# A change to a kernel

A Trainium2 kernel in raw Bass. Each change is traced through the code before it is run; then its result is given, and at the end why.

## The inputs

From the reference program:

~~~python
kernel_name = 'mk_flamingo_gated_d4_seqx_r4_a23e6f'
~~~

The reference program's inputs, by name, type and shape:

~~~text
x: float32 [8, 256, 256]
ctx_1024: float32 [8, 256, 256]
mask_BxS2_bf1: bool [8, 256]
g_xattn: float32 [4]
g_ffn: float32 [4]
L0_ffn_w_gate: float32 [704, 256]
L0_ffn_w_up: float32 [704, 256]
L0_ffn_w_down: float32 [256, 704]
L1_xattn_Wq: float32 [256, 1024]
L1_xattn_Wk: float32 [256, 1024]
L1_xattn_Wv: float32 [256, 1024]
L1_xattn_Wo: float32 [1024, 256]
L1_xattn_bo: float32 [256]
L1_ffn_gate_W: float32 [8, 256]
L1_ffn_w1_e: float32 [8, 256, 1024]
L1_ffn_w3_e: float32 [8, 256, 1024]
L1_ffn_w2_e: float32 [8, 1024, 256]
L1_ffn_w1_s: float32 [8, 256, 128]
L1_ffn_w3_s: float32 [8, 256, 128]
L1_ffn_w2_s: float32 [8, 128, 256]
L2_xattn_W_out: float32 [256, 256]
L2_xattn_b_out: float32 [256]
L2_ffn_w_gate: float32 [768, 256]
L2_ffn_w_up: float32 [768, 256]
L2_ffn_w_down: float32 [256, 768]
L3_ffn_w_gate: float32 [1024, 256]
L3_ffn_w_up: float32 [1024, 256]
L3_ffn_w_down: float32 [256, 1024]
~~~

## The kernel

This version passes the check below. Parts that the changes do not touch are left out, as marked.

~~~python
from contextlib import ExitStack
import concourse.bass as bass
from concourse import mybir
P = 128
F32 = mybir.dt.float32
F32R = mybir.dt.float32r
BF16 = mybir.dt.bfloat16
U32 = mybir.dt.uint32
I32 = mybir.dt.int32
U8 = mybir.dt.uint8
ALU = mybir.AluOpType
ACT = mybir.ActivationFunctionType
AX = mybir.AxisListType
B, S, D = 8, 256, 256
TILES = B * S // P
KD = D // P
# ... lines 17 to 20 left out
class Chain:
    def __init__(self, sem, per):
        self.sem, self.per = sem, per
    def turn(self, eng, n):
        self.eng, self.n, self.j = eng, n, 0
        return self
    def link(self, ins):
        ins.then_inc(self.sem, 1)
        self.j += 1
        assert self.j <= self.per
        self.eng.wait_ge(self.sem, self.n * self.per + self.j)
# ... lines 32 to 34 left out
    def sb(self, name, shape, dt=F32):
        return self.ctx.enter_context(self.nc.sbuf_tensor(name, shape, dt))
    def sem(self, name):
        return self.ctx.enter_context(self.nc.semaphore(name))
# ... lines 39 to 57 left out
    def sb(self, name, shape, dt=F32):
        return self.ctx.enter_context(self.nc.sbuf_tensor(f"{self.name}_{name}", shape, dt))
    def ps(self, name, shape, dt=F32):
        return self.ctx.enter_context(self.nc.psum_tensor(f"{self.name}_{name}", shape, dt))
    def sem(self, name):
        self.sems.append(self.nc.alloc_semaphore(f"{self.name}_{name}"))
        return self.sems[-1]
# ... lines 65 to 80 left out
    def turn(u, par):
        for lag, step in steps:
            if not isinstance(u, int) or 0 <= u - lag < n:
                step(u - lag, (par - lag) % 2)
    first = most + 2 + most % 2
# ... lines 86 to 100 left out
        self.core, self.nc = core, core.nc
# ... lines 102 to 108 left out
        self.done = st.sem("ln_done")
    def vector_stats(self, dve, t, par, x_done=None):
# ... lines 111 to 135 left out
def later(t):
    return not isinstance(t, int) or t >= 2
def transpose_weights(nc, pe, act, parts, ps, ident, ready, filled, copied):
    for g, (blocks, out) in enumerate(parts):
# ... lines 140 to 152 left out
        self.ps = [st.ps(f"{name}{k}", [P, 512]) for k in range(n)]
# ... lines 154 to 157 left out
        self.banks, self.eng = banks, eng
        self.base, self.count, self.pos = [0] * banks.n, [0] * banks.n, 0
# ... lines 160 to 165 left out
        for _ in range(uses):
# ... lines 167 to 173 left out
        use = self.use()
# ... lines 175 to 185 left out
        before = [b + c for b, c in zip(self.base, self.count)]
        self.base, self.count, self.pos = [i * e + b for e, b in zip(each, before)], [0] * self.banks.n, 0
# ... lines 188 to 193 left out
        st = Stage(nc, ctx, "load")
        norm = Norm(core, st)
        x_in, const_a, g_in = [st.sem(f"x_in{h}") for h in range(4)], st.sem("const_a"), st.sem("g_in")
        tanh_done = st.sem("tanh_done")
        graw = st.sb("graw", [P, 8])
        block = ctx.enter_context(nc.Block())
        @block.sync
        def _(sp):
            for h in range(4):
                q = TILES // 4
                sp.dma_start(core.x[:, h * q:(h + 1) * q, :],
                             ins["x"].rearrange("b (h p) d -> p (b h) d", p=P)[:, h * q:(h + 1) * q, :]
                             ).then_inc(x_in[h], 16)
        @block.scalar
        def _(act):
            act.dma_start(graw[:, 0:4], ins["g_xattn"].partition_broadcast(P)).then_inc(g_in, 16)
            act.dma_start(graw[:, 4:8], ins["g_ffn"].partition_broadcast(P)).then_inc(g_in, 16)
            act.wait_ge(g_in, 32)
            nc.scalar.activation(core.tg[:, :], graw[:, :], ACT.Tanh).then_inc(tanh_done, 1)
            act.wait_ge(tanh_done, 1)
        @block.gpsimd
        def _(pool):
            nc.gpsimd.memset(core.minus_half[:, :], -0.5).then_inc(const_a, 1)
            nc.gpsimd.memset(core.eps[:, :], LN_EPS)
            nc.gpsimd.memset(core.ident[:, :], 0.0).then_inc(const_a, 1)
            pool.wait_ge(const_a, 2)
            nc.gpsimd.affine_select(out=core.ident[:, :], in_=core.ident[:, :], compare_op=ALU.not_equal, fill=1.0,
                                    base=0, pattern=[[-1, P]], channel_multiplier=1).then_inc(const_a, 1)
            norm.gpsimd_all(pool)
# ... lines 223 to 250 left out
        st = Stage(nc, ctx, "fa")
# ... lines 252 to 268 left out
        block = ctx.enter_context(nc.Block())
# ... lines 270 to 272 left out
        def _(sp):
            load_batches(sp, core, ins, xs, xs_in, lambda e, n: e.wait_ge(scores, n),
                         cs, cs_in, lambda e, n: e.wait_ge(scores, n))
# ... lines 276 to 326 left out
        def _(pool):
            norm.gpsimd_all(pool)
# ... lines 329 to 360 left out
    def __init__(self, nc, st, name, width, bufs=2):
# ... lines 362 to 375 left out
        def blocks(ap):
            return ap.rearrange("p (b k) -> p b k", k=self.BLOCK)
# ... lines 378 to 393 left out
    def gpsimd(self, pool, n, par, dst, dst_free=None):
# ... lines 395 to 406 left out
def stage_fp4_ffn(nc, core, ins):
    tg = core.tg[:, 4:5]
    FF = ins["L0_ffn_w_gate"].shape[0]
# ... lines 410 to 422 left out
            ps = st.ps("ps", [P, 2, 4 * P])
# ... lines 424 to 438 left out
            def _(sp):
                for w, name in enumerate(("L0_ffn_w_gate", "L0_ffn_w_up")):
                    sp.dma_start(nat[:, w, 0:FT - 1, :], ins[name][0:FULL, :].rearrange("(r p) k -> p r k", p=P)
                                 ).then_inc(w_in[w], 16)
                    sp.dma_start(nat[0:FF - FULL, w, FT - 1, :], ins[name][FULL:FF, :]).then_inc(w_in[w], 16)
                sp.dma_start(natd[:, :, 0:FF], ins["L0_ffn_w_down"].rearrange("(r p) k -> p r k", p=P)
                             ).then_inc(w_in[2], 16)
# ... lines 446 to 456 left out
            def _(pool):
                nc.gpsimd.memset(nat[FF - FULL:P, :, FT - 1, :], 0.0).then_inc(padded, 1)
                pool.wait_ge(padded, 1)
                nc.gpsimd.memset(natdq[:, :, FF:FP], 0.0).then_inc(padded, 1)
                for w in range(2):
                    quant.gpsimd(pool, w, w, natq[:, w, :, :].rearrange("p r k -> p (r k)"))
                for r in range(2):
                    quantd.gpsimd(pool, r, r, natdq[:, r, 0:FF])
            @block.tensor
            def _(pe):
                pe.wait_ge(padded, 2)
                transpose_weights(nc, pe, None, parts, ps, core.ident[:, :], ready, filled, copied)
            @block.scalar
            def _(act):
                transpose_weights(nc, None, act, parts, ps, core.ident[:, :], ready, filled, copied)
# ... lines 472 to 587 left out
def stage_cross_attention(nc, core, ins):
    HEADS, DH = 16, 64
    INNER = HEADS * DH
    PAIRS = HEADS // 2
    GROUP = 4
# ... lines 593 to 597 left out
        st = Stage(nc, ctx, "ca")
# ... lines 599 to 625 left out
        block = ctx.enter_context(nc.Block())
# ... lines 627 to 863 left out
        def _(pool):
            nc.gpsimd.memset(qT[:, :, :, :], 0.0).then_inc(const, 1)
            pool.wait_ge(bias_ready, 1)
            with pool.Fori(0, TILES) as t:
                nc.gpsimd.tensor_tensor(core.x[:, t, :], core.x[:, t, :], bias[:, :], ALU.add).then_inc(bias_added, 1)
            norm.gpsimd_all(pool)
# ... lines 870 to 880 left out
        keep = Stage(nc, outer, "moe")
# ... lines 882 to 899 left out
            both = st.sb("both", [P, TILES, E], BF16)
            before = st.sb("before", [P, P], BF16)
# ... lines 902 to 1066 left out
def moe_experts(nc, core, ins, x_list, y_list, table, slot):
# ... lines 1068 to 1071 left out
    with ExitStack() as ctx:
        st = Stage(nc, ctx, "me")
# ... lines 1074 to 1086 left out
        y_ps, y_ready, y_out = st.sem("y_ps"), st.sem("y_ready"), st.sem("y_out")
        scattered = st.sem("scattered")
        block = ctx.enter_context(nc.Block())
        LAST = TILES * 3 + E
# ... lines 1091 to 1189 left out
            def store_y(t, turns):
                act.wait_ge(y_ready, turns)
                act.dma_start(y_tiles[:, t, :], y[:, :]).then_inc(y_out, 16)
# ... lines 1193 to 1224 left out
        def _(pool):
            for t in range(TILES):
                for j in range(slot.shape[2]):
                    nc.gpsimd.indirect_dma_start(
                        out=x_list, out_offset=bass.IndirectOffsetOnAxis(ap=slot[:, t, j:j + 1], axis=0),
                        in_=core.xn[:, t, :], in_offset=None).then_inc(scattered, 16)
            pool.wait_ge(scattered, 16 * slot.shape[1] * slot.shape[2])
# ... lines 1232 to 1234 left out
        st = Stage(nc, ctx, "mc")
# ... lines 1236 to 1240 left out
        block = ctx.enter_context(nc.Block())
        @block.sync
        def _(sp):
            sp.dma_start(shared[:, :, :], y_list[0:TILES * P, :].rearrange("(t p) d -> p t d", p=P)
                         ).then_inc(shared_in, 16)
# ... lines 1246 to 1277 left out
def stage_local_attention(nc, core, ins):
    HEADS, W = 16, 64
    DH = D // HEADS
    PAIRS = HEADS // 2
    PK = PAIRS // KD
    UNITS = S // W
# ... lines 1284 to 1286 left out
    with ExitStack() as ctx:
        st = Stage(nc, ctx, "la")
# ... lines 1289 to 1293 left out
        own = st.sb("own", [P, 8])
# ... lines 1295 to 1313 left out
        block = ctx.enter_context(nc.Block())
# ... lines 1315 to 1345 left out
        PER = (2 * UNITS, 2 * UNITS, UNITS, 4)
# ... lines 1347 to 1373 left out
        def _(pe):
# ... lines 1375 to 1409 left out
            def turn(b, par, nb):
# ... lines 1411 to 1449 left out
        def _(act):
# ... lines 1451 to 1472 left out
            def turn(b, par, nb):
# ... lines 1474 to 1538 left out
        def _(pool):
# ... lines 1540 to 1545 left out
            nc.gpsimd.affine_select(out=own[:, :], in_=own[:, :], compare_op=ALU.is_ge, fill=0.0, base=0,
                                    pattern=[[-DH, 8]], channel_multiplier=1).then_inc(const, 1)
            pool.wait_ge(const, 6)
            nc.gpsimd.affine_select(out=own[:, :], in_=own[:, :], compare_op=ALU.is_ge, fill=0.0, base=DH - 1,
                                    pattern=[[DH, 8]], channel_multiplier=-1).then_inc(const, 1)
            for h in range(2):
                pool.wait_ge(const, 7 + h)
                half = masks[h * W:(h + 1) * W, :, :, :]
                nc.gpsimd.affine_select(out=half, in_=half, compare_op=ALU.is_ge, fill=NEG, base=W,
                                        pattern=[[0, 2], [0, 4], [-1, P]], channel_multiplier=1).then_inc(const, 1)
# ... lines 1556 to 1564 left out
            def spread(b, par, nb):
# ... lines 1566 to 1589 left out
def stage_int_ffn(nc, core, ins):
    FF = ins["L2_ffn_w_gate"].shape[0]
# ... lines 1592 to 1594 left out
    with ExitStack() as outer:
        keep = Stage(nc, outer, "if")
# ... lines 1597 to 1601 left out
        with ExitStack() as ctx:
# ... lines 1603 to 1609 left out
            ps = st.ps("ps", [P, 2, 512])
# ... lines 1611 to 1626 left out
            def _(sp):
                for w, name in enumerate(("L2_ffn_w_gate", "L2_ffn_w_up", "L2_ffn_w_down")):
                    cols = ins[name].shape[1]
                    sp.dma_start(nat[w].rearrange("p (r k) -> p r k", k=cols),
                                 ins[name].rearrange("(r p) k -> p r k", p=P)).then_inc(w_in[w], 16)
            @block.vector
            def _(dve):
# ... lines 1634 to 1637 left out
                for w in range(3):
                    def blocks(ap):
                        return ap.rearrange("p (b k) -> p b k", k=BLOCK)
# ... lines 1641 to 1656 left out
            def _(pool):
                pool.wait_ge(x_max, 1)
                nc.gpsimd.partition_all_reduce(xall[:, :], xmax[:, :], P, bass.bass_isa.ReduceOp.max
                                               ).then_inc(x_all, 1)
            @block.tensor
            def _(pe):
                transpose_weights(nc, pe, None, parts, ps, core.ident[:, :], ready, filled, copied)
            @block.scalar
            def _(act):
                transpose_weights(nc, None, act, parts, ps, core.ident[:, :], ready, filled, copied)
# ... lines 1667 to 1669 left out
def int_gate_up(nc, core, wT, scal, gate, up):
    FF = gate.shape[2]
    HALF = FF // 2
    with ExitStack() as ctx:
        st = Stage(nc, ctx, "ig")
# ... lines 1675 to 1677 left out
        reach = st.sb("reach", [P, 2])
        ps_x = st.ps("ps_x", [P, 512])
        ps = [st.ps(f"ps{j}", [P, 512]) for j in range(4)]
# ... lines 1681 to 1683 left out
        maxed, merged, reached, ends = st.sem("maxed"), st.sem("merged"), st.sem("reached"), Chain(st.sem("ends"), 12)
        block = ctx.enter_context(nc.Block())
# ... lines 1686 to 1709 left out
        def _(act):
# ... lines 1711 to 1716 left out
            def keep(t, par):
# ... lines 1718 to 1725 left out
        def _(dve):
# ... lines 1727 to 1736 left out
            def maxima(t, par):
# ... lines 1738 to 1742 left out
                nc.vector.tensor_tensor(all_max[:, :], all_max[:, :], tile_max[:, par, :], ALU.max
                                        ).then_inc(merged, 1)
                dve.wait_ge(merged, t + 1)
# ... lines 1746 to 1754 left out
        def _(pool):
            pool.wait_ge(ends.sem, 1)
            nc.gpsimd.partition_all_reduce(reach[:, :], most[:, :], P, bass.bass_isa.ReduceOp.max).then_inc(reached, 1)
def int_gating(nc, core, scal, magic, gate, up):
    FF = gate.shape[2]
    SIG = 65536.0
    for phase in range(2):
        with ExitStack() as ctx:
            st = Stage(nc, ctx, f"ip{phase}")
            a, b, c, d, gi = (st.sb(n, [P, 2, FF]) for n in ("a", "b", "c", "d", "gi"))
            tile_max, all_max, reach = st.sb("tile_max", [P, 2]), st.sb("all_max", [P, 1]), st.sb("reach", [P, 1])
# ... lines 1766 to 1768 left out
            product, maxed, merged, reached = (st.sem(n) for n in ("product", "maxed", "merged", "reached"))
            ends = Chain(st.sem("ends"), 12)
# ... lines 1771 to 1773 left out
            def _(act):
                nc.scalar.preload_act_table(ACT.Sigmoid)
                def first(t, par):
# ... lines 1777 to 1794 left out
            def _(dve):
                nc.vector.memset(all_max[:, :], 0.0).then_inc(cleared, 1)
                dve.wait_ge(cleared, 1)
                def integers(t, par):
# ... lines 1799 to 1802 left out
                    if later(t):
                        dve.wait_ge(product, t - 1)
# ... lines 1805 to 1810 left out
                def sigmoid(t, par):
                    dve.wait_ge(sm_ready, t + 1)
                    if later(t):
                        dve.wait_ge(product, t - 1)
                    nc.vector.tensor_scalar(d[:, par, :], c[:, par, :], MAGIC, SIG - 1.0, ALU.subtract, ALU.min
                                            ).then_inc(si_ready, 1)
                def maxima(t, par):
                    dve.wait_ge(product, t + 1)
# ... lines 1819 to 1822 left out
                    nc.vector.tensor_tensor(all_max[:, :], all_max[:, :], tile_max[:, par:par + 1], ALU.max
                                            ).then_inc(merged, 1)
                    dve.wait_ge(merged, t + 1)
# ... lines 1826 to 1845 left out
            def _(pool):
                def body(t, par):
# ... lines 1848 to 1853 left out
                    nc.gpsimd.tensor_tensor(gate[:, t, :], gi[:, par, :], other, ALU.mult).then_inc(product, 1)
# ... lines 1855 to 1858 left out
def int_down(nc, core, tg, wdT, scal, magic, gate):
    FF = gate.shape[2]
    FT = FF // P
    with ExitStack() as ctx:
        st = Stage(nc, ctx, "id")
# ... lines 1864 to 1870 left out
        block = ctx.enter_context(nc.Block())
        @block.scalar
        def _(act):
# ... lines 1874 to 1878 left out
            def back(t, par):
                for c in range(2):
                    act.wait_ge(h_ps, 2 * t + c + 1)
                    if later(t):
                        act.wait_ge(out_ps, t - 1)
                    nc.scalar.activation(hT[:, par, 3 * c:3 * c + 3, :].rearrange("p k n -> p (k n)"),
                                         ps_h[c][:, 0:3 * P], ACT.Copy).then_inc(hT_ready, 1)
            schedule(act, TILES, ((0, front), (2, back)))
        @block.tensor
        def _(pe):
            def front(t, par):
                pe.wait_ge(h_ready, t + 1)
                if not isinstance(t, int) or t >= 1:
                    pe.wait_ge(hT_ready, 2 * t)
                for c in range(2):
                    for j in range(3):
                        f = 3 * c + j
                        last = nc.tensor.transpose(ps_h[c][:, j * P:(j + 1) * P], h[:, par, f * P:(f + 1) * P],
                                                   core.ident[:, :])
                    last.then_inc(h_ps, 1)
            def back(t, par):
                if later(t):
# ... lines 1901 to 1910 left out
        def _(dve):
            def front(t, par):
                dve.wait_ge(a_ready, t + 1)
                if later(t):
# ... lines 1915 to 1919 left out
                residual(nc, dve, core, scal[:, 16:17], ps_o[par][:, 0:D], t, x_done)
                norm.vector_stats(dve, t, par, x_done)
            schedule(dve, TILES, ((1, front), (3, back), (4, lambda t, par: norm.vector_apply(dve, t, par))))
        @block.gpsimd
# ... lines 1924 to 1947 stand in the diff
        xT, cT = st.sb("xT", [P, 2, KD, S]), st.sb("cT", [P, 2, KD, D])
        gs = st.sb("gs", [P, 2, 2, S])
        ps_x, ps_c, ps_p, ps_g = (st.ps(n, [P, 2, 2, S]) for n in ("ps_x", "ps_c", "ps_p", "ps_g"))
# ... lines 1951 to 1972 stand in the diff
                pe.wait_ge(xs_in[par], 16 * (b // 2 + 1))
                pe.wait_ge(cs_in[par], 16 * (b // 2 + 1))
                if later(b):
                    pe.wait_ge(xT_ready, b - 1)
                    pe.wait_ge(cT_ready, b - 1)
                for src, ps in ((xs, ps_x), (cs, ps_c)):
                    for kt in range(KD):
                        for h in range(2):
                            last = nc.tensor.transpose(ps[:, par, kt, h * P:(h + 1) * P],
                                                       src[:, par, h, kt * P:(kt + 1) * P], core.ident[:, :])
                last.then_inc(turned, 1)
            def back(b, par):
                pe.wait_ge(xT_ready, b + 1)
                pe.wait_ge(cT_ready, b + 1)
                if later(b):
# ... lines 1988 to 1994 left out
                last.then_inc(products, 1)
            pipeline(pe, B, front, back)
        @block.scalar
        def _(act):
            def front(b, par):
                act.wait_ge(turned, b + 1)
                if later(b):
                    act.wait_ge(products, b - 1)
                nc.scalar.activation(xT[:, par, :, :], ps_x[:, par, :, :], ACT.Copy).then_inc(xT_ready, 1)
            def back(b, par):
                act.wait_ge(products, b + 1)
                if later(b):
                    act.wait_ge(g_out[par], 16 * (b // 2))
                nc.scalar.activation(gs[:, par, :, :], ps_g[:, par, :, :], ACT.Copy, scale=LR).then_inc(gs_ready, 1)
            def store(b, par):
                act.wait_ge(gs_ready, b + 1)
                act.dma_start(gd[bass.ds(b, 1), 0:S * S].rearrange("o (h p t) -> p (o h) t", p=P, t=S),
                              gs[:, par, :, :]).then_inc(g_out[par], 16)
# ... lines 2013 to 2017 left out
        def _(dve):
            def front(b, par):
                dve.wait_ge(turned, b + 1)
                if later(b):
                    dve.wait_ge(products, b - 1)
                nc.vector.tensor_copy(cT[:, par, :, :], ps_c[:, par, :, :]).then_inc(cT_ready, 1)
            def back(b, par):
                dve.wait_ge(products, b + 1)
# ... lines 2026 to 2238 stand in the diff
        st = Stage(nc, ctx, "so")
        norm = Norm(core, st)
        ps = [st.ps(f"ps{j}", [P, 512]) for j in range(4)]
        y_ps, x_done = st.sem("y_ps"), st.sem("x_done")
        block = ctx.enter_context(nc.Block())
        @block.tensor
        def _(pe):
            for t in range(TILES):
                b, half = divmod(t, 2)
                if t >= 4:
                    pe.wait_ge(x_done, t - 3)
                for h in range(KD):
                    last = nc.tensor.transpose(ps[t % 4][:, h * P:(h + 1) * P],
                                               y_all[:, h, b, half * P:(half + 1) * P], core.ident[:, :])
                last.then_inc(y_ps, 1)
        @block.vector
        def _(dve):
# ... lines 2256 to 2262 left out
            with dve.Fori(0, TILES // 4 - 1) as i:
# ... lines 2264 to 2271 left out
        def _(pool):
            norm.gpsimd_all(pool)
def stage_bit_ffn(nc, core, ins):
    FF = ins["L3_ffn_w_gate"].shape[0]
# ... lines 2276 to 2278 left out
    with ExitStack() as outer:
        keep = Stage(nc, outer, "bf")
        wT = keep.sb("wT", [P, 2, KD, FF], BF16)
# ... lines 2282 to 2288 left out
        with ExitStack() as ctx:
# ... lines 2290 to 2292 left out
            part, total = st.sb("part", [P, 3]), st.sb("total", [P, 3])
            inv = st.sb("inv", [P, 3])
            ps = st.ps("ps", [P, 2, 2 * 512], BF16)
            w_in = [st.sem(f"w_in{w}") for w in range(3)]
            steps = Chain(st.sem("steps"), 40)
# ... lines 2298 to 2311 left out
            def _(sp):
                for w, name in enumerate(("L3_ffn_w_gate", "L3_ffn_w_up", "L3_ffn_w_down")):
                    cols = ins[name].shape[1]
                    sp.dma_start(nat[w][:, :].rearrange("p (r k) -> p r k", k=cols),
                                 ins[name].rearrange("(r p) k -> p r k", p=P)).then_inc(w_in[w], 16)
            @block.vector
            def _(dve):
# ... lines 2319 to 2321 left out
                nc.vector.tensor_copy(ident16[:, :], core.ident[:, :]).then_inc(ones_ready, 1)
# ... lines 2323 to 2342 left out
            def _(pool):
                pool.wait_ge(summed, 3)
                nc.gpsimd.partition_all_reduce(total[:, :], part[:, :], P, bass.bass_isa.ReduceOp.add
                                               ).then_inc(reduced, 1)
            @block.tensor
            def _(pe):
                pe.wait_ge(ones_ready, 3)
                transpose_weights(nc, pe, None, parts, ps, ident16[:, :], ready, filled, copied)
            @block.scalar
            def _(act):
                act.wait_ge(ones_ready, 3)
                for w in range(3):
                    act.wait_ge(clipped, w + 1)
                    nc.scalar.activation(tern[w][:, :], nat[w][:, :], ACT.Identity, bias=magic[:, 1:2]
                                         ).then_inc(tern_ready, 1)
                transpose_weights(nc, None, act, parts, ps, ident16[:, :], ready, filled, copied)
        bit_tiles(nc, core, wT, wdT, ident16, magic, xr, xs, wscale, c_up, c_out)
def bit_tiles(nc, core, wT, wdT, ident16, magic, xr, xs, wscale, c_up, c_out):
    FF = wT.shape[3]
# ... lines 2362 to 2364 left out
    with ExitStack() as ctx:
        st = Stage(nc, ctx, "bt")
# ... lines 2367 to 2369 left out
        hi = st.sb("hi", [P, 2, FF], BF16)
# ... lines 2371 to 2385 left out
        block = ctx.enter_context(nc.Block())
# ... lines 2387 to 2417 left out
        def _(pool):
            def body(t, par):
# ... lines 2420 to 2429 left out
        def _(dve):
# ... lines 2431 to 2436 left out
            def product(t, par):
# ... lines 2438 to 2463 left out
            def add(t, par):
# ... lines 2465 to 2505 left out
def build(nc, ins, out, stages=99):
    with ExitStack() as ctx:
        core = Core(nc, ctx)
        core.x = core.sb("x_res", [P, TILES, D])
        core.xn = core.sb("x_norm", [P, TILES, D])
        core.ident = core.sb("ident", [P, P])
        core.minus_half = core.sb("minus_half", [P, 1])
        core.eps = core.sb("eps", [P, 1])
        core.carrier = core.sb("carrier", [P, CARRIERS])
        core.tg = core.sb("tanh_g", [P, 8])
# ... lines 2516 to 2520 left out
        st = Stage(nc, ctx, "store")
        stored = st.sem("stored")
        block = ctx.enter_context(nc.Block())
        @block.sync
        def _(sp):
            sp.dma_start(out.rearrange("b (h p) d -> p (b h) d", p=P), core.x[:, :, :]).then_inc(stored, 16)
            sp.wait_ge(stored, 16)
# ... lines 2528 to 2548 left out
~~~

## The check

Each version is built for the chip and then run in the instruction-level simulator with its race detector on. The run must end, and the outputs must be finite and agree with the reference within bounds. A version can fail by a data race, a semaphore race, a deadlock, NaN or inf, wrong values, a read of memory that it has not written, or a refusal by the build. The simulator fills memory that was never written with NaN and refuses most reads of bytes that still belong to an earlier tile.

## Change 1, to the kernel above

~~~diff
--- before.py
+++ after.py
@@ -1924,24 +1924,23 @@
         def _(pool):
             norm.gpsimd_all(pool)
 def stage_scan(nc, core, ins):
-    TB = 16
-    NBLK = S // TB
+    TB, TG = 16, 4
+    NBLK, NG = S // TB, S // TG
     LR = 1.0 / D
-    GROUP = TB * B
-    assert GROUP == P
-    ROW = TB * S + TB
-    gd = nc.dram_tensor("scan_g", [B, NBLK * ROW], F32, kind="Internal").ap()
-    gdiag = nc.dram_tensor("scan_g_diag", [NBLK, B, TB, TB], F32, kind="Internal").ap()
+    ROW = TG * S + TG
+    PAIRS = NBLK * (NBLK + 1) // 2
+    gd = nc.dram_tensor("scan_g", [B, NG * ROW], F32, kind="Internal").ap()
+    band = nc.dram_tensor("scan_g_band", [NG, B, TG, 2 * TG], F32, kind="Internal").ap()
     with ExitStack() as outer:
         keep = Stage(nc, outer, "sc")
         p0 = keep.sb("p0", [P, KD, B, S])
-        gp = keep.sb("gp", [P, NBLK, S])
+        gm = keep.sb("gm", [P, PAIRS, B, TB])
         y_all = keep.sb("y_all", [P, KD, B, S])
-        scan_products(nc, core, ins, gd, gdiag, p0, gp, LR, TB)
-        scan_steps(nc, core, gdiag, p0, gp, y_all, LR, TB)
+        scan_products(nc, core, ins, gd, band, p0, gm, LR, TG)
+        scan_steps(nc, core, gd, band, p0, gm, y_all, LR, TB, TG)
         scan_output(nc, core, y_all)
-def scan_products(nc, core, ins, gd, gdiag, p0, gp, LR, TB):
-    NBLK = S // TB
+def scan_products(nc, core, ins, gd, band, p0, gm, LR, TG):
+    NG = S // TG
     with ExitStack() as ctx:
         st = Stage(nc, ctx, "sp")
         xs, cs = st.sb("xs", [P, 2, 2, D]), st.sb("cs", [P, 2, 2, D])
@@ -1951,22 +1950,22 @@
         xs_in, cs_in, g_out = [[st.sem(f"{n}{j}") for j in range(2)] for n in ("xs_in", "cs_in", "g_out")]
         turned, xT_ready, cT_ready, products, p0_ready, gs_ready = (st.sem(n) for n in (
             "turned", "xT_ready", "cT_ready", "products", "p0_ready", "gs_ready"))
-        diag_out, gp_in = st.sem("diag_out"), st.sem("gp_in")
+        band_out, gm_clear = st.sem("band_out"), st.sem("gm_clear")
         block = ctx.enter_context(nc.Block())
         @block.sync
         def _(sp):
             load_batches(sp, core, ins, xs, xs_in, lambda e, n: e.wait_ge(turned, n),
                          cs, cs_in, lambda e, n: e.wait_ge(turned, n))
-            for par in range(2):
-                sp.wait_ge(g_out[par], 16 * B // 2)
             for b in range(B):
-                rows = gd[b, :].rearrange("(k r) -> k r", k=NBLK)[:, 0:TB * S].rearrange("k (s t) -> k s t", t=S)
-                sp.dma_start(gdiag[:, b, :, :], rows[:, :, 0:TB]).then_inc(diag_out, 16)
-            for b in range(B):
-                sp.dma_start(gp[b * TB:(b + 1) * TB, :, :],
-                             gd[b, 0:S * S].rearrange("(k s t) -> s k t", s=TB, t=S)).then_inc(gp_in, 16)
-            sp.wait_ge(diag_out, 16 * B)
-            sp.wait_ge(gp_in, 16 * B)
+                sp.wait_ge(g_out[b % 2], 16 * (b // 2 + 1))
+                rows = gd[b, :].rearrange("(n r) -> n r", n=NG)[:, 0:TG * S].rearrange("n (i t) -> n i t", t=S)
+                sp.dma_start(band[0:NG - 1, b, :, :], rows[0:NG - 1, :, 0:2 * TG]).then_inc(band_out, 16)
+                sp.dma_start(band[NG - 1, b, :, 0:TG], rows[NG - 1, :, 0:TG]).then_inc(band_out, 16)
+            sp.wait_ge(band_out, 2 * 16 * B)
+        @block.gpsimd
+        def _(pool):
+            nc.gpsimd.memset(gm[:, :, :, :], 0.0).then_inc(gm_clear, 1)
+            pool.wait_ge(gm_clear, 1)
         @block.tensor
         def _(pe):
             def front(b, par):
@@ -2026,213 +2025,214 @@
                 nc.vector.tensor_scalar(p0[:, :, bass.ds(b, 1), :].rearrange("p h o t -> p (h o) t"),
                                         ps_p[:, par, :, :], 1.0, None, ALU.mult).then_inc(p0_ready, 1)
             pipeline(dve, B, front, back)
-def scan_steps(nc, core, gdiag, p0, gp, y_all, LR, TB):
-    NBLK = S // TB
-    EARLY = TB - 4
+def scan_steps(nc, core, gd, band, p0, gm, y_all, LR, TB, TG):
+    NBLK, NG = S // TB, S // TG
+    PER = TB // TG
     C = KD * B
+    SENT = NG - 2
+    SPLIT = (0, 1, 2)
     with ExitStack() as ctx:
         st = Stage(nc, ctx, "ss")
-        g = st.sb("g", [P, 2, B, TB, TB])
-        mask = st.sb("mask", [P, B])
-        gm = st.sb("gm", [P, 2, NBLK, B, TB])
-        v = st.sb("v", [P, C, TB])
-        y = st.sb("y", [P, 2, C, TB])
-        nq = st.sb("nq", [P, C, TB])
-        part = st.sb("part", [P, 2, C])
-        adds = st.sb("adds", [P, 2, C, TB])
-        left = st.sb("left", [P, C, TB])
-        a = st.sb("a", [P, C, TB + 1])
-        ra = st.sb("ra", [P, C, TB])
-        z = st.sb("z", [P, C, TB])
+        gb = st.sb("gb", [P, 2, PER, B, TG, 2 * TG])
+        v = st.sb("v", [P, C, S])
+        nq = st.sb("nq", [P, 2, C])
+        adds = st.sb("adds", [P, 2, C, 2 * TG])
+        left = st.sb("left", [P, 2, C, 2 * TG])
+        far = st.sb("far", [P, C, TG])
+        az = st.sb("az", [P, 2, C, 1 + TG])
+        ra = st.sb("ra", [P, C])
+        z = st.sb("z", [P, 2, KD, TG, B])
         zT = st.sb("zT", [P, NBLK, KD, P])
-        ps_z = [st.ps(f"ps_z{h}", [P, 512]) for h in range(KD)]
+        ps_z = [st.ps(f"ps_z{j}", [P, 512]) for j in range(2)]
         acc = [st.ps(f"acc{j}", [P, KD, 512]) for j in range(2)]
-        mask_steps = Chain(st.sem("mask_steps"), 3)
-        g_in = [st.sem(f"g_in{j}") for j in range(2)]
-        gm_ready, acc_ready, z_ps, zT_ready, z_early, z_ready = (st.sem(n) for n in (
-            "gm_ready", "acc_ready", "z_ps", "zT_ready", "z_early", "z_ready"))
-        v_ready, v_all, y_ready, y_stored = (st.sem(n) for n in ("v_ready", "v_all", "y_ready", "y_stored"))
-        adds_ready, ra_ready = st.sem("adds_ready"), st.sem("ra_ready")
+        gb_in = [st.sem(f"gb_in{j}") for j in range(2)]
+        gm_in = [st.sem(f"gm_in{n}") for n in range(NBLK)]
+        v_ready, y_ready, yz_ready, z_ready = (st.sem(n) for n in ("v_ready", "y_ready", "yz_ready", "z_ready"))
+        z_ps, zT_ready, acc_ready, merged = (st.sem(n) for n in ("z_ps", "zT_ready", "acc_ready", "merged"))
         own = st.sem("own")
-        OWN = 4 * (TB - 1) + 2 + 2 * (TB - 2) + 2
         block = ctx.enter_context(nc.Block())
-        def blocks(eng, body):
-            body(0, 0)
-            body(1, 1)
-            with eng.Fori(0, NBLK // 2 - 2) as i:
-                body(2 * i + 2, 0)
-                body(2 * i + 3, 1)
-            body(NBLK - 2, 0)
-            body(NBLK - 1, 1)
-        def is_last(k):
-            return isinstance(k, int) and k == NBLK - 1
         def by_batch(ap):
             return ap.rearrange("p (h b) -> p h b", b=B) if len(ap.shape) == 2 else ap.rearrange(
                 "p (h b) t -> p h b t", b=B)
+        def pair(n, k):
+            return n * (n + 1) // 2 + k
         @block.sync
         def _(sp):
-            def body(k, par):
-                if later(k):
-                    sp.wait_ge(v_ready, TB * (k - 1))
-                sp.dma_start(g[:, par, :, :, :].rearrange("p b s t -> p (b s t)"),
-                             gdiag.rearrange("k b s t -> k (b s t)")[bass.ds(k, 1), :].rearrange("o n -> (o n)")
-                             .partition_broadcast(P)).then_inc(g_in[par], 16)
-            blocks(sp, body)
+            def load_band(k):
+                groups = band.rearrange("n b i c -> n (b i c)")
+                full = PER if k < NBLK - 1 else PER - 1
+                sp.dma_start(gb[:, k % 2, 0:full, :, :, :].rearrange("p g b i c -> p (g b i c)"),
+                             groups[PER * k:PER * k + full, :].rearrange("n r -> (n r)").partition_broadcast(P)
+                             ).then_inc(gb_in[k % 2], 16)
+                if full < PER:
+                    sp.dma_start(gb[:, k % 2, full, :, :, 0:TG],
+                                 band[NG - 1, :, :, 0:TG].partition_broadcast(P)).then_inc(gb_in[k % 2], 16)
+            def load_gm(n):
+                for b in range(B):
+                    rows = gd[b, 0:S * S].rearrange("(k s t) -> s k t", s=TB, t=S)
+                    sp.dma_start(gm[b:P:B, pair(n, 0):pair(n, n) + 1, b, :],
+                                 rows[:, 0:n + 1, TB * n:TB * (n + 1)]).then_inc(gm_in[n], 16)
+            load_band(0)
+            load_gm(0)
+            load_band(1)
+            load_gm(1)
+            for k in range(2, NBLK):
+                load_gm(k)
+                sp.wait_ge(v_ready, TB * (k - 1) + 1)
+                load_band(k)
         @block.scalar
         def _(act):
             nc.scalar.preload_act_table(ACT.Sigmoid)
-            def body(k, par):
-                if later(k):
-                    act.wait_ge(y_stored, k - 1)
-                for j in range(TB):
-                    act.wait_ge(v_ready, TB * k + j + 1)
-                    nc.scalar.activation(y[:, par, :, j], v[:, :, j], ACT.Sigmoid).then_inc(y_ready, 1)
-            blocks(act, body)
+            for t in range(S):
+                m, i = divmod(t, TG)
+                act.wait_ge(v_ready, t + 1)
+                nc.scalar.activation(y_all[:, :, :, t], by_batch(v[:, :, t]), ACT.Sigmoid).then_inc(y_ready, 1)
+                if m < SENT:
+                    if i == 0 and m >= 2:
+                        act.wait_ge(z_ready, m - 1)
+                    nc.scalar.activation(az[:, m % 2, :, 1 + i], v[:, :, t], ACT.Sigmoid).then_inc(yz_ready, 1)
+                if i == 1 and 0 < m <= SENT:
+                    k, g = divmod(m - 1, PER)
+                    rows = slice(32 * g, 32 * (g + 1))
+                    act.wait_ge(z_ps, m)
+                    nc.scalar.activation(zT[rows, k, :, :].rearrange("p h n -> p (h n)"),
+                                         ps_z[(m - 1) % 2][rows, 0:KD * P], ACT.Copy).then_inc(zT_ready, 1)
         @block.vector
         def _(dve):
             count = [0]
-            def step(k, ins):
+            def step(ins):
                 ins.then_inc(own, 1)
                 count[0] += 1
-                return OWN * k + count[0]
-            def result(k):
-                dve.wait_ge(own, OWN * k + count[0])
-            def first_v(k, par):
-                for lo, hi, done in ((0, 2, v_ready), (2, TB, v_all)):
-                    if isinstance(k, int) and k == 0:
-                        ins = nc.vector.tensor_copy(by_batch(v[:, :, :])[:, :, :, lo:hi], p0[:, :, :, lo:hi])
+                return count[0]
+            def product(out, t, c0, c1):
+                m, i = divmod(t, TG)
+                k, g = divmod(m, PER)
+                return nc.vector.tensor_tensor(
+                    by_batch(out), gb[:, k % 2, g, :, i, c0:c1].unsqueeze(1).broadcast_to([P, KD, B, c1 - c0]),
+                    y_all[:, :, :, t:t + 1].broadcast_to([P, KD, B, c1 - c0]), ALU.mult)
+            def decayed(out, t, src, n):
+                return nc.vector.scalar_tensor_tensor(
+                    out, nq[:, t % 2, :].unsqueeze(2).broadcast_to([P, C, n]), 1.0, src, ALU.add, ALU.mult)
+            def token(t):
+                m, i = divmod(t, TG)
+                behind = TG - 1 - i
+                reach = behind if m == NG - 1 else behind + TG
+                old = behind if i == 0 else reach
+                yt = y_all[:, :, :, t]
+                if t % TB == 0:
+                    k = t // TB
+                    dve.wait_ge(gb_in[k % 2], 16 * (k // 2 + 1) + (16 if k == NBLK - 1 else 0))
+                dve.wait_ge(y_ready, t + 1)
+                if reach == 0:
+                    return
+                nq_done = step(nc.vector.scalar_tensor_tensor(by_batch(nq[:, t % 2, :]), yt, -LR, yt,
+                                                              ALU.mult, ALU.mult))
+                adds_done = step(product(adds[:, t % 2, :, 0:old], t, i + 1, i + 1 + old))
+                first = 1 if i in SPLIT else old
+                dve.wait_ge(own, nq_done)
+                left_done = step(decayed(left[:, t % 2, :, 0:first], t, v[:, :, t + 1:t + 1 + first], first))
+                if m < NG - 1:
+                    if i == 0:
+                        a_done = step(decayed(az[:, m % 2, :, 0:1], t, az[:, 1 - m % 2, :, 0:1], 1))
                     else:
-                        ins = nc.vector.tensor_tensor(
-                            by_batch(v[:, :, :])[:, :, :, lo:hi],
-                            acc[par][:, :, 0:P].rearrange("p h (b t) -> p h b t", b=B)[:, :, :, lo:hi],
-                            by_batch(a[:, :, 0:1]).broadcast_to([P, KD, B, hi - lo]), ALU.mult)
-                    ins.then_inc(done, 1)
-            def weigh(k, par, lo, hi):
-                return nc.vector.tensor_tensor(z[:, :, lo:hi], y[:, par, :, lo:hi], ra[:, :, lo:hi], ALU.mult)
-            def token(k, par, j):
-                yj = y[:, par, :, j]
-                dve.wait_ge(y_ready, TB * k + j + 1)
-                step(k, nc.vector.scalar_tensor_tensor(nq[:, :, j], yj, -LR, yj, ALU.mult, ALU.mult))
-                nq_done = OWN * k + count[0]
-                if j < TB - 1:
-                    step(k, nc.vector.tensor_tensor(by_batch(part[:, 0, :]),
-                                                    g[:, par, :, j, j + 1].unsqueeze(1).broadcast_to([P, KD, B]),
-                                                    by_batch(yj), ALU.mult))
-                dve.wait_ge(own, nq_done)
-                if j < TB - 1:
-                    left_done = step(k, nc.vector.scalar_tensor_tensor(part[:, 1, :], nq[:, :, j], 1.0,
-                                                                       v[:, :, j + 1], ALU.add, ALU.mult))
-                step(k, nc.vector.scalar_tensor_tensor(a[:, :, j + 1], nq[:, :, j], 1.0, a[:, :, j],
-                                                       ALU.add, ALU.mult))
-                if j < TB - 1:
+                        n = 1 + i if m < SENT else 1
+                        if n > 1:
+                            dve.wait_ge(yz_ready, t)
+                        a_done = step(decayed(az[:, m % 2, :, 0:n], t, az[:, m % 2, :, 0:n], n))
+                dve.wait_ge(own, left_done)
+                nc.vector.tensor_tensor(v[:, :, t + 1:t + 1 + first], adds[:, t % 2, :, 0:first],
+                                        left[:, t % 2, :, 0:first], ALU.add).then_inc(v_ready, 1)
+                if old > first:
+                    left_done = step(decayed(left[:, t % 2, :, first:old], t, v[:, :, t + 1 + first:t + 1 + old],
+                                             old - first))
+                if i == 2 and m < NG - 1:
+                    c0 = (m + 1) % PER * TG
+                    if m == 0:
+                        past = p0[:, :, :, TG:2 * TG]
+                    else:
+                        past = acc[(m + 1) // PER % 2][:, :, 0:P].rearrange("p h (b t) -> p h b t", b=B)[
+                            :, :, :, c0:c0 + TG]
+                        dve.wait_ge(acc_ready, m)
+                    dve.wait_ge(own, a_done)
+                    nc.vector.tensor_tensor(by_batch(far[:, :, :]), past,
+                                            by_batch(az[:, m % 2, :, 0:1]).broadcast_to([P, KD, B, TG]), ALU.mult
+                                            ).then_inc(merged, 1)
+                if old > first:
                     dve.wait_ge(own, left_done)
-                    nc.vector.tensor_tensor(v[:, :, j + 1], part[:, 0, :], part[:, 1, :], ALU.add
-                                            ).then_inc(v_ready, 1)
-                rest = TB - (j + 2)
-                if rest > 0:
-                    if j == 0:
-                        dve.wait_ge(v_all, k + 1)
-                    dve.wait_ge(adds_ready, (TB - 2) * k + j + 1)
-                    step(k, nc.vector.scalar_tensor_tensor(
-                        left[:, :, 0:rest], nq[:, :, j:j + 1].broadcast_to([P, C, rest]), 1.0,
-                        v[:, :, j + 2:TB], ALU.add, ALU.mult))
-                    result(k)
-                    step(k, nc.vector.tensor_tensor(v[:, :, j + 2:TB], left[:, :, 0:rest],
-                                                    adds[:, j % 2, :, 0:rest], ALU.add))
-                if j == EARLY and not is_last(k):
-                    nc.vector.reciprocal(ra[:, :, 0:EARLY], a[:, :, 1:EARLY + 1]).then_inc(ra_ready, 1)
-            def body(k, par):
-                count[0] = 0
-                if isinstance(k, int) and k == 0:
-                    nc.vector.memset(a[:, :, 0:1], 1.0)
-                else:
-                    dve.wait_ge(acc_ready, k)
-                first_v(k, par)
-                dve.wait_ge(g_in[par], 16 * (k // 2 + 1))
-                dve.wait_ge(v_ready, TB * k + 1)
-                for j in range(TB):
-                    token(k, par, j)
-                if not is_last(k):
-                    result(k)
-                    n = step(k, nc.vector.reciprocal(ra[:, :, EARLY:TB], a[:, :, EARLY + 1:TB + 1]))
-                    step(k, nc.vector.tensor_copy(a[:, :, 0], a[:, :, TB]))
-                    dve.wait_ge(own, n)
-                    weigh(k, par, EARLY, TB).then_inc(z_ready, 1)
-                    assert count[0] == OWN, count
-                    result(k)
-                    for h in range(KD):
-                        dve.wait_ge(z_ps, KD * k + h + 1)
-                        nc.vector.tensor_scalar(zT[:, bass.ds(k, 1), h, :].rearrange("p o n -> p (o n)"),
-                                                ps_z[h][:, 0:P], 1.0, None, ALU.mult).then_inc(zT_ready, 1)
-            blocks(dve, body)
-        @block.gpsimd
-        def _(pool):
-            link = mask_steps.turn(pool, 0).link
-            link(nc.gpsimd.memset(mask[:, :], 1.0))
-            link(nc.gpsimd.affine_select(out=mask[:, :], in_=mask[:, :], compare_op=ALU.is_ge, fill=0.0, base=0,
-                                         pattern=[[-TB, B]], channel_multiplier=1))
-            link(nc.gpsimd.affine_select(out=mask[:, :], in_=mask[:, :], compare_op=ALU.is_ge, fill=0.0,
-                                         base=TB - 1, pattern=[[TB, B]], channel_multiplier=-1))
-            SLICES = 8
-            def spread(k, par, s0, n):
-                return nc.gpsimd.tensor_tensor(
-                    gm[:, par, s0:s0 + n, :, :],
-                    gp[:, s0:s0 + n, bass.ds(TB * k, TB)].unsqueeze(2).broadcast_to([P, n, B, TB]),
-                    mask[:, :].unsqueeze(1).unsqueeze(3).broadcast_to([P, n, B, TB]), ALU.mult)
-            def store_y(k, par):
-                nc.gpsimd.tensor_copy(y_all[:, :, :, bass.ds(TB * k, TB)].rearrange("p h b t -> p (h b) t"),
-                                      y[:, par, :, :]).then_inc(y_stored, 1)
-            def body(k, par):
-                for j in range(TB - 2):
-                    rest = TB - (j + 2)
-                    pool.wait_ge(y_ready, TB * k + j + 1)
-                    if j == 0:
-                        pool.wait_ge(g_in[par], 16 * (k // 2 + 1))
-                    nc.gpsimd.tensor_tensor(by_batch(adds[:, j % 2, :, :])[:, :, :, 0:rest],
-                                            g[:, par, :, j, j + 2:TB].unsqueeze(1).broadcast_to([P, KD, B, rest]),
-                                            by_batch(y[:, par, :, j:j + 1]).broadcast_to([P, KD, B, rest]), ALU.mult
-                                            ).then_inc(adds_ready, 1)
-                    n = j - (TB - 2 - SLICES)
-                    if n >= 0 and not (isinstance(k, int) and k + 2 >= NBLK):
-                        last = spread(k + 2, par, n * NBLK // SLICES, NBLK // SLICES)
-                        if n == SLICES - 1:
-                            last.then_inc(gm_ready, 1)
-                    if j == 4 and not (isinstance(k, int) and k == 0):
-                        store_y(k - 1, 1 - par)
-                    if j == EARLY and not is_last(k):
-                        pool.wait_ge(ra_ready, k + 1)
-                        nc.gpsimd.tensor_tensor(z[:, :, 0:EARLY], y[:, par, :, 0:EARLY], ra[:, :, 0:EARLY], ALU.mult
-                                                ).then_inc(z_early, 1)
-            spread(1, 1, 0, 1).then_inc(gm_ready, 1)
-            blocks(pool, body)
-            pool.wait_ge(y_ready, S)
-            store_y(NBLK - 1, 1)
+                    rest_done = step(nc.vector.tensor_tensor(v[:, :, t + 1 + first:t + 1 + old],
+                                                             adds[:, t % 2, :, first:old],
+                                                             left[:, t % 2, :, first:old], ALU.add))
+                if i == 0 and m < NG - 1:
+                    step(product(v[:, :, TG * (m + 1):TG * (m + 2)], t, TG, 2 * TG))
+                if i == 2 and m < NG - 1:
+                    dve.wait_ge(own, rest_done)
+                    dve.wait_ge(merged, m + 1)
+                    cols = v[:, :, TG * (m + 1):TG * (m + 2)]
+                    step(nc.vector.tensor_tensor(cols, cols, far[:, :, :], ALU.add))
+                if i == TG - 1 and m < SENT:
+                    dve.wait_ge(own, a_done)
+                    ra_done = step(nc.vector.reciprocal(ra[:, :], az[:, m % 2, :, 0]))
+                    dve.wait_ge(own, ra_done)
+                    dve.wait_ge(yz_ready, t + 1)
+                    if m >= 2:
+                        dve.wait_ge(z_ps, m - 1)
+                    nc.vector.tensor_tensor(z[:, m % 2, :, :, :].rearrange("p h i b -> p h b i"),
+                                            by_batch(az[:, m % 2, :, 1:1 + TG]),
+                                            by_batch(ra[:, :].unsqueeze(2)).broadcast_to([P, KD, B, TG]), ALU.mult
+                                            ).then_inc(z_ready, 1)
+            step(nc.vector.memset(az[:, 1, :, 0:1], 1.0))
+            nc.vector.tensor_copy(by_batch(v[:, :, 0:TG]), p0[:, :, :, 0:TG]).then_inc(v_ready, 1)
+            for t in range(S):
+                token(t)
         @block.tensor
         def _(pe):
-            for n in range(1, NBLK):
-                par = n % 2
-                def products(s, h):
-                    return nc.tensor.matmul(acc[par][:, h, 0:P], zT[:, s, h, :],
-                                            gm[:, par, s, :, :].rearrange("p b t -> p (b t)"),
-                                            start=False, stop=(s == n - 1))
-                if n >= 3:
-                    pe.wait_ge(v_all, n - 1)
+            def start_block(n):
                 for h in range(KD):
-                    nc.tensor.matmul(acc[par][:, h, 0:P], core.ident[:, :], p0[:, h, :, TB * n:TB * (n + 1)],
-                                     start=True, stop=False)
-                pe.wait_ge(gm_ready, n)
-                for s in range(n - 1):
-                    for h in range(KD):
-                        products(s, h)
-                pe.wait_ge(z_early, n)
-                pe.wait_ge(z_ready, n)
+                    nc.tensor.matmul(acc[n % 2][:, h, 0:P], core.ident[:, :], p0[:, h, :, TB * n:TB * (n + 1)],
+                                     start=True, stop=True, skip_group_check=True)
+            def whole(n, k):
                 for h in range(KD):
-                    nc.tensor.transpose(ps_z[h][:, 0:P], z[:, h * B:(h + 1) * B, :].rearrange("p b t -> p (b t)"),
-                                        core.ident[:, :]).then_inc(z_ps, 1)
+                    nc.tensor.matmul(acc[n % 2][:, h, 0:P], zT[:, k, h, :],
+                                     gm[:, pair(n, k), :, :].rearrange("p b t -> p (b t)"),
+                                     start=False, stop=True, skip_group_check=True)
+            def group(n, m, c0):
+                k, g = divmod(m, PER)
+                rows = slice(32 * g, 32 * (g + 1))
                 for h in range(KD):
-                    pe.wait_ge(zT_ready, KD * (n - 1) + h + 1)
-                    last = products(n - 1, h)
-                last.then_inc(acc_ready, 1)
+                    last = nc.tensor.matmul(
+                        acc[n % 2][:, h, 0:P].rearrange("p (b t) -> p b t", b=B)[:, :, c0:TB],
+                        zT[rows, k, h, :], gm[rows, pair(n, k), :, c0:TB],
+                        start=False, stop=True, skip_group_check=True)
+                return last
+            pe.wait_ge(gm_in[0], 16 * B)
+            start_block(0)
+            pe.wait_ge(gm_in[1], 16 * B)
+            start_block(1)
+            for m in range(SENT):
+                k, g = divmod(m, PER)
+                rows = slice(32 * g, 32 * (g + 1))
+                pe.wait_ge(z_ready, m + 1)
+                if m >= 2:
+                    pe.wait_ge(zT_ready, m - 1)
+                for h in range(KD):
+                    last = nc.tensor.matmul(ps_z[m % 2][rows, h * P:(h + 1) * P],
+                                            z[:, m % 2, h, :, :].rearrange("p i b -> p (i b)"), core.ident[:, :],
+                                            start=True, stop=True)
+                last.then_inc(z_ps, 1)
+                pe.wait_ge(zT_ready, m + 1)
+                if g < 2:
+                    group(k, m, TG * (g + 2)).then_inc(acc_ready, 1)
+                else:
+                    group(k + 1, m, 0).then_inc(acc_ready, 1)
+                if k + 1 < NBLK and g < 2:
+                    group(k + 1, m, 0)
+                    for s in range(k * (g + 1) // 3, k * (g + 2) // 3):
+                        whole(k + 1, s)
+                if k + 2 < NBLK and g == PER - 1:
+                    pe.wait_ge(gm_in[k + 2], 16 * B)
+                    start_block(k + 2)
+                    for s in range((k + 1) // 3):
+                        whole(k + 2, s)
 def scan_output(nc, core, y_all):
     tg = core.tg[:, 3:4]
     with ExitStack() as ctx:
~~~

### Trace

1. Hunks in order.
- `stage_scan`: `TG=4`, `NG=64`, `ROW=1028`, `PAIRS=136`; `gdiag` becomes `band`, and `gp` becomes `gm` [128,136,8,16].
- `scan_products`: `sp` copies `band` per batch; `pool` clears `gm`; semaphores `band_out`, `gm_clear`.
- `scan_steps`: new `gb`, `v` over all of S, `az`, `far`, `z`; banks `ps_z` (2) and `acc` (4); semaphores `gb_in`, `gm_in`, `yz_ready`, `merged` and others; all five streams rewritten, gpsimd removed.

2. Space. `gm` is 17408*4 = 68 KiB and `p0`, `y_all` are 16 each, so 100 KiB. `core.x`, `core.xn` and `ident` add 32.5. `scan_steps` adds `gb` 8, `v` 16, `zT` 16 and about 4 of small tensors, so about 177 KiB. The Trainium skill's SBUF page gives about 208 usable. PSUM uses six banks.

3. Is `band` the right slice? Element n*1028 + i*256 + c equals (4n+i)*256 + 4n+c, so it is G[4n+i, 4n+c]. The furthest read, n=63 with i=3, c=3, is 64764+771 = 65535, the last stored element. For n=63 only columns 0:4 are copied, and `load_band(15)` loads three full groups plus `0:TG` of the fourth, so the unwritten half is never read. Token 252 has `reach = behind` = 3 and touches c=1..3. Each batch copy waits `g_out[b % 2]` at 16*(b//2+1); stores of one parity are serialised by `back`. The closing wait is 2*16*8 = 256. Closed.

4. `gm` clearing: the memset finishes under `pool.wait_ge(gm_clear, 1)` inside the earlier block, and the DMAs are in the next one. `gm[b:P:B, ...]` puts G[16k+s,16n+t] on partition 8s+b, stepping partitions in dim 0 only, as a DMA needs. Off-batch entries stay zero.

5. `gb` reuse. `load_band(k)` waits `v_ready` 16(k-1)+1. The first increment covers v[0:4], and token t raises it to t+2, so 17 (k=2) means token 15 issued its add after `wait_ge(own, left_done)`; `own` is cumulative, so its `adds` product had read `gb`. Last block: parity 1 receives 8+1 DMAs, and the wait is 16*8+16 = 144. `gm_in[n]` is waited only at its full 128. Closed.

6. Token arithmetic, t=0: `old`=3, `first`=1; v[1] is finished, then v[2:4], then `product` writes v[4:8] for the first time from c=4..7. t=1: `old`=6, v[2], then v[3:8]. t=2: `old`=5, v[3], v[4:8], then `far` = p0[4:8]*a is added after `rest_done` and `merged`. t=3: `first`=`old`=4, v[4:8] decays and is published whole. `v_ready` is 5, which t=4 needs.

Is the v add at i=3, which does not touch `own`, seen by the next token's `left`? Token t+1 waits `y_ready` t+2, and ScalarE raises that only after `v_ready` t+2. Ordered. At t=255 `reach`=0 returns; `v_ready` ends at 256, exactly ScalarE's last wait.

7. `adds`, `left` and `nq` alternate by t%2. Each token's `wait_ge(own, nq_done)` covers all earlier steps, so same-engine reads do not depend on issue order, which the skill's VectorE page warns is insufficient. Product operands have three free dimensions; `far` has only one PSUM input.

8. `az`: token i decays columns 0..i after `yz_ready` t (tokens 0..t-1 copied), while ScalarE writes column 1+i: disjoint bytes. At i=3, `yz_ready` t+1 and `a_done` precede the z product, so z_i = y_i/A_i. At m=0 the source is `az[:, 1, :, 0:1]`, memset to 1.0 as step 1, complete before use. Slot reuse: ScalarE waits `z_ready` m-1, the product of group m-2. Group 62 updates column 0 only. Closed.

9. Transposition. z viewed as (i b) gives 32 columns; the matmul with `ident` writes ps_z rows 32g+8i+b, that is 8s+b, matching `gm`. Both halves use start=True in one bank, which clears bits and not data, and neither accumulates later. z reuse waits `z_ps` m-1; ps_z reuse waits `zT_ready` m-1. ScalarE copies into the same partitions it reads.

10. Contributions to block n. `whole(n,s)`: s < (n-1)//3 at the end of block n-2, then (n-1)//3..2(n-1)//3 and on to n-1 during block n-1. For n=5: 0; 1; 2,3. For n=15: 0..3, 4..8, 9..13. All s<n-1 appear once, and `zT` is complete for each. Block n-1 gives its four groups with c0=0. Inside the block, g=0 writes columns 8 up and g=1 columns 12 up.

Is g=3 counted twice, since the band already feeds the next block's columns 0:4? `far` for those columns is read at i=2 of group 4k+3, before its `z_ready` at i=3, so the later `group(k + 1, m, 0)` cannot reach that read. Group 2 goes directly to block k+1, and its near group is served by the band. No double count.

11. PSUM collision of `far` with PE. At group m VectorE waits `acc_ready` m; PE may still run the tail of m'=m-1, then stops at `z_ready` m+1, raised after the read. Tail for g'=0,1: writes acc[(k'+1)%2] while the read is of block k'. For g'=2: no tail. For g'=3: the tail starts block k'+2 in acc[k'%2] while block k'+1 is read. Always different banks. `start_block(k+2)` overwrites a bank whose last read was at group 4k+2. Last trip: m=61 raises `acc_ready` to 62, which group 62 needs.

12. Row tiles: 32-row groups start at 0/32/64/96, legal by the TensorE page. Two groups of different g hitting one bank are separated by `wait_ge(zT_ready, m + 1)`, whose chain passes through a later PE matmul, and matmuls complete in order. A group followed by `whole` in the same bank shares rows with the full array; the skill's measured collision concerns different row tiles of one mode. A small doubt remains.

13. Deadlock. ScalarE at t=4m+1 publishes y first, then waits `z_ps` m, needing `z_ready` m from token 4m-1, already past. VectorE at 4m+2 waits `acc_ready` m, needing that copy and `gm_in`. `load_gm(k+2)` is issued after `v_ready` 16k+1, while PE wants it at the end of block k. No cycle.

14. Weighing. No fault was found. The riskiest new access is the `far` read of `acc` beside running accumulation; `dve.wait_ge(acc_ready, m)` together with the bank parity and PE's next `z_ready` wait closes it. Residual doubt is the check's treatment of 32-row matmuls, `skip_group_check` and the partition-stepped DMA. The forecast is a pass.

Verdict before the run: it passes the check (chance of passing: 82 in 100).

### Result

The version passed the check. It also gave the right result on a Trainium2 chip.

## Why change 1 passed

A near version failed with a data race:

~~~text
PsumBankConflict: PSUM bank conflict (core 0): DVE READ(ss_acc0) and the earlier PE WRITE(ss_acc0) both use PSUM bank 2, partitions 0-31, and nothing orders them: the earlier instruction is PE instruction #6227 and engine DVE is only synchronized with PE instructions through #6226.
Prior Instruction I-15145 :  PE Matmult out=[dt.float32@ss_acc0_set:[[1024, 128], [1, 128]]] in=[dt.float32@sc_gm_set+384:[[17408, 128], [1, 128]], dt.float32@ss_zT_set:[[4096, 128], [1, 128]]] start_tensor_calc=False stop_tensor_calc=True tile_size=(128, 128) tile_position=(0, 0) 
[cut]
~~~

From that version to this one:

~~~diff
--- before.py
+++ after.py
@@ -2207,4 +2207,6 @@
             pe.wait_ge(gm_in[0], 16 * B)
             start_block(0)
+            pe.wait_ge(gm_in[1], 16 * B)
+            start_block(1)
             for m in range(SENT):
                 k, g = divmod(m, PER)
@@ -2224,13 +2226,12 @@
                     group(k + 1, m, 0).then_inc(acc_ready, 1)
                 if k + 1 < NBLK and g < 2:
-                    if g == 0:
-                        pe.wait_ge(gm_in[k + 1], 16 * B)
-                        if k >= 1:
-                            pe.wait_ge(merged, TB // TG * k - 1)
-                        start_block(k + 1)
                     group(k + 1, m, 0)
-                if k + 1 < NBLK:
-                    for s in range(g * k // PER, (g + 1) * k // PER):
+                    for s in range(k * (g + 1) // 3, k * (g + 2) // 3):
                         whole(k + 1, s)
+                if k + 2 < NBLK and g == PER - 1:
+                    pe.wait_ge(gm_in[k + 2], 16 * B)
+                    start_block(k + 2)
+                    for s in range((k + 1) // 3):
+                        whole(k + 2, s)
 def scan_output(nc, core, y_all):
     tg = core.tg[:, 3:4]
~~~

The easiest place to break is the `far` read of `acc` while PE keeps accumulating. VectorE at group m waits only `dve.wait_ge(acc_ready, m)`, and PE matmuls issued after that increment are unordered with the read until PE's next `pe.wait_ge(z_ready, m + 1)`.

In the near version `whole(k + 1, s)` also ran at g=2 and g=3. For k=1, `range(g * k // PER, (g + 1) * k // PER)` is empty up to g=2 and gives s=0 at g=3, m=7. There `group(k + 1, m, 0).then_inc(acc_ready, 1)` raises the count to 8, and `whole(2, 0)` follows. Group 8 waits for 8 and reads block 9//4 = 2, in `acc0`. The message names that write: `sc_gm_set+384` is pair 3, which is `pair(2, 0)`; PE #6227 comes just after the synchronized #6226.

Now `whole(k + 1, s)` stands only under g < 2, where the next read is of block k. At g=2 nothing follows the increment. At g=3 the tail goes to block k+2, in the other accumulator. The deciding rule, that PE and VectorE may not touch one bank and quadrant unordered, is on the PSUM skill page and in the message.

The removed `merged` wait is covered: the last read of the old block, at group 4k+2, precedes the `z_ready` that admits m=4k+3.

The trace in hindsight. The forecast was right. Step 11 decided it: it followed PE's tail for g=0 to 3 and found it always in another accumulator than the next `far` read, which is exactly what the near version violates. Step 10's split for n=5 (0; 1; 2,3) and n=15 (0..3, 4..8, 9..13) recounts correctly, as do 65535, 144 and the final `v_ready` of 256. Step 12 left a doubt about 32-row groups beside full-array `whole` matmuls; the correct chip run settles it for this kernel only, and the passed check settles the doubt about `skip_group_check` and the partition-stepped DMA.

To carry over. When matmuls are redistributed around a semaphore increment that releases a PSUM reader, list every matmul issued after that increment up to PE's next wait on the reader, and check that none touches the bank and quadrant being read or carries a term the reader needs.
